# A change to a kernel

A Trainium2 kernel in raw Bass. Each change is traced through the code before it is run; then its result is given, and at the end why.

## The inputs

The reference program's inputs, by name, type and shape:

~~~text
x: float32 [8, 128, 128]
ctx_2048: float32 [8, 128, 256]
itok_Bx1_68_817: int32 [8, 1]
L0_attn_ln_gamma: float32 [128]
L0_attn_ln_beta: float32 [128]
L0_attn_Wq: float32 [128, 1024]
L0_attn_Wk: float32 [128, 1024]
L0_attn_Wv: float32 [128, 1024]
L0_attn_Wo: float32 [1024, 128]
L0_xattn_b: float32 [128]
L0_ffn_router_w: float32 [8, 128]
L0_ffn_gate_w: float32 [8, 256, 128]
L0_ffn_up_w: float32 [8, 256, 128]
L0_ffn_down_w: float32 [8, 128, 256]
~~~

## The kernel

This version passes the check below. Parts that the changes do not touch are left out, as marked.

~~~python
from contextlib import ExitStack
import concourse.bass as bass
from concourse import mybir
F32 = mybir.dt.float32
F32R = mybir.dt.float32r
BF16 = mybir.dt.bfloat16
F16 = mybir.dt.float16
I32 = mybir.dt.int32
ALU = mybir.AluOpType
ACT = mybir.ActivationFunctionType
AX_X = mybir.AxisListType.X
SIZE = {F32: 4, F32R: 4, BF16: 2, F16: 2, I32: 4}
P = 128
B = 8
D = 128
H = 16
DH = 64
HU = 4
UB = H // HU
NU = B * UB
GB = 2
NG = B // GB
TG = H // 2
NT = NG * TG
XH = D // H
PARTS = 3
KROWS = PARTS * PARTS * XH
KMAX = KROWS + 2 * PARTS
KALL = KMAX + PARTS
VC = PARTS * XH + 1
EPS = 1e-5
E = 8
FI = 256
NTOK = B * P
NF = NG * E
PT_LAG, PV_LAG = 2, 3
TAIL = UB - 1 + PV_LAG
XLEAD = 2 * UB
XS = NU - XLEAD
ST_LAG = XLEAD
PX_LAG = ST_LAG + 2
XTAIL = UB - 1 + PX_LAG
X2T = XTAIL + 4
ROUTE = XTAIL + 6
SX_ALT = XLEAD + 2 * (TAIL - UB + 1)
EL_DVE = 16
W0 = NU - UB
F0 = NU + UB * 2
STEPS = F0 + NF + 3
assert UB * (GB - 1) + X2T + 1 < XLEAD + 2 * (F0 - NU)
def x_items(n):
    if n < XS:
        return ()
    return (n - XS,) if n < NU else (XLEAD + 2 * (n - NU), XLEAD + 2 * (n - NU) + 1)
def mask_parts():
    import numpy as np
    rest, out = np.float32(-1e12), []
    for _ in range(PARTS):
        top = np.array([rest], np.float32).view(np.uint32) & np.uint32(0xFFFF0000)
        out.append(float(top.view(np.float32)[0]))
        rest = np.float32(rest - np.float32(out[-1]))
    assert rest == 0
    return out
def decoder_layer(nc, x_in, ctx_in, seq_len, gamma, beta, wq, wk, wv, wo, key_bias, router_w, gate_w, up_w,
                  down_w, out):
    stack = ExitStack()
    with stack:
        sem = lambda name: stack.enter_context(nc.semaphore(name))
        KB = 1024
        base = (nc.sbuf_base + 63) // 64 * 64
        ARENA = 207 * KB
        stack.enter_context(nc.sbuf_tensor("arena", [P, ARENA // 4 + 16], F32))
        def at(name, kb, shape, dt=F32):
            n = SIZE[dt]
            for size in shape[1:]:
                n *= size
            assert kb * KB + n <= ARENA, name
            return nc.alloc_sbuf_tensor_at(name, shape, dt, offset=base + int(kb * KB))
        def shelf(kb, end):
            cur = [kb * KB]
            def put(name, shape, dt=F32):
                n = SIZE[dt]
                for size in shape[1:]:
                    n *= size
                t = nc.alloc_sbuf_tensor_at(name, shape, dt, offset=base + cur[0])
                cur[0] += (n + 31) // 32 * 32
                assert cur[0] <= end * KB, name
                return t
            return put
        X = at("X", 0, [P, B, D])
# ... lines 91 to 94 left out
        CV = at("CV", 16, [P, B, D])
        QP = at("QP", 20, [P, H, NTOK], BF16)
        KP = at("KP", 52, [P, H, NTOK], BF16)
# ... lines 98 to 103 left out
        VP = at("VP", 180, [P, 3, HU * D])
        EX = at("EX", 186, [P, 3, HU * P])
        PTs = at("PTs", 192, [P, 3, HU * P])
        WK = at("WK", 132, [P, H * DH])
        WQ = at("WQ", 136, [P, H * DH])
        WV = at("WV", 140, [P, H * DH])
        WKT = at("WKT", 144, [P, 8, D])
        WVT = at("WVT", 164, [P, 8, D])
        WQBD = at("WQBD", 168, [P, 8, 2, D])
        WOBD = at("WOBD", 186, [P, 8, 2, D])
        XHAT = at("XHAT", 20, [P, B, D])
        XTF = at("XTF", 24, [D, NTOK])
        put = shelf(52, 84)
        CK = put("CK", [P, B, D])
        CKT = put("CKT", [P, B, D])
        KR = put("KR", [D, P])
        KT = put("KT", [D, 2, PARTS, P], BF16)
        BROW = put("BROW", [1, P])
        BRES = put("BRES", [1, P])
        BPT = put("BPT", [1, PARTS, P], BF16)
        SLI = put("SLI", [B, 1], I32)
        SLF = put("SLF", [B, 1])
        KIX = put("KIX", [B, P])
        MPT = put("MPT", [B, PARTS, P], BF16)
        put = shelf(116, 132)
        XV = put("XV", [P, B, H, VC], BF16)
        E32 = put("E32", [P, 2, HU * P])
        PXS = put("PXS", [P, 2, H, VC])
        NMX2 = put("NMX2", [P, 2, H])
        MXT = put("MXT", [H, 2, PARTS, P], BF16)
        MR = put("MR", [H, P])
        WTE = put("WTE", [P, GB, E])
        EH = at("EH", 172, [P, 4, HU * P], F16)
        EL = at("EL", 176, [P, 4, HU * P], F16)
        WH = [at("WGh", 148, [D, E, FI], F32R), at("WUh", 132, [D, E, FI], F32R)]
        WL = [at("WGl", 156, [D, E, FI], F32R), at("WUl", 140, [D, E, FI], F32R)]
        WD = at("WD", 164, [P, E, 2, D])
        GRAW = at("GRAW", 84, [P, 2 * E, D])
        URAW = at("URAW", 92, [P, 2 * E, D])
        DRAW = at("DRAW", 100, [P, E, 2, P])
        X2Th = at("X2Th", 84, [D, NG, GB * P], F32R)
        X2Tl = at("X2Tl", 88, [D, NG, GB * P], F32R)
        SG = at("SG", 92, [P, 2, 2, GB * P])
        HT = at("HT", 96, [P, 2, 2, GB * P])
        Z = at("Z", 100, [P, B, D])
        OUT = at("OUT", 104, [P, B, D])
        put = shelf(108, 116)
        LG, PR, EQ, HOT1, HOT2, WT = (put(n, [P, NG, GB, E]) for n in ("LG", "PR", "EQ", "HOT1", "HOT2", "WT"))
        ROWS = put("ROWS", [P, 8, GB])
        NUM = put("NUM", [P, D])
        XR = put("XR", [P, H])
        put = shelf(198, 207)
        ID = put("ID", [P, P])
        ONES = put("ONES", [P, P], BF16)
        Y = put("Y", [P, 2, D])
        QT = put("QT", [P, 2, PARTS, P], BF16)
        QR = put("QR", [D, P])
        QTN = put("QTN", [P, D])
        GBC = put("GBC", [P, 2])
        HALF = put("HALF", [P, B])
        NMX = put("NMX", [P, 4, HU])
        SUM = put("SUM", [P, 4, HU])
        RCP = put("RCP", [P, 4, HU])
        BST = put("BST", [P, B, 6])
        BMV = put("BMV", [P, B, 2])
        VE = put("VE", [P, B])
        RS = put("RS", [P, B])
        TST = put("TST", [P, 6])
        TMV = put("TMV", [P, 2, 2])
        TVE = put("TVE", [P, 2])
        TRS = put("TRS", [P, 2])
        RW = put("RW", [D, E])
        RWh = put("RWh", [D, E], F32R)
        RWl = put("RWl", [D, E], F32R)
        bank = [stack.enter_context(nc.psum_tensor(f"bank{i}", [P, 512], F32)) for i in range(8)]
        T_BANK, V_BANK, S_BANK, PT_BANK, ACC = 0, 1, (2, 3), 4, 6
        G_BANK, U_BANK, ST_BANK, PX_BANK, SX_BANK, Y_BANK = 0, 1, (2, 3), 4, 5, 6
        sx_bank = lambda x: bank[Y_BANK] if SX_ALT <= x < SX_ALT + 12 and x % 2 else bank[SX_BANK]
        TURNED = bank[7][:, 0:P]
        MX_T = bank[7][0:H, P:2 * P]
        ROUTER = bank[7][:, 2 * P:2 * P + GB * E]
        dram = lambda name, shape, dt: nc.dram_tensor(name, shape, dt, kind="Internal").ap()
        k_rows = dram("k_rows", [PARTS, PARTS, XH * H, NTOK], BF16)
        q_rows = dram("q_rows", [B, PARTS, PARTS, XH * H, P], BF16)
        m_rows = dram("m_rows", [B, PARTS * H, P], BF16)
# ... lines 189 to 203 left out
        m_out = [sem(f"m_out{b}") for b in range(B)]
        m_in = [sem(f"m_in{b}") for b in range(B)]
# ... lines 206 to 210 left out
        def due(n, first, every, count):
            i, off = divmod(n - first, every)
            return i if off == 0 and 0 <= i < count else None
        k_step = lambda b: 2 * b + 3
        q_step = lambda b: UB * b + TAIL + 2
        by_dve = lambda m: m < EL_DVE and m % 2 == 1
        def el_done(m):
            mine = by_dve(m)
            return s["el_dve" if mine else "el_pool"], sum(by_dve(i) == mine for i in range(m + 1))
        @block.sync
        def _(sp):
# ... lines 222 to 235 left out
            def keys_out(b):
                sp.wait_ge(s["kt_done"], b + 1)
                for i in range(PARTS):
                    sp.dma_start(k_rows[i].rearrange("j r k -> r j k")[:, :, b * P:(b + 1) * P],
                                 KT[:, b % 2, :, :]).then_inc(k_out[b % 2], 16)
            def queries(b):
                sp.wait_ge(s["qt_done"], b + 1)
                for j in range(PARTS):
                    sp.dma_start(q_rows[b].rearrange("i j r q -> j r i q")[j], QT[:, b % 2, :, :]).then_inc(q_out[b], 16)
                sp.wait_ge(q_out[b], 16 * PARTS)
                sp.dma_start(QP[0:KROWS, :, b * P:(b + 1) * P],
                             q_rows[b].rearrange("i j (d h) q -> (i j d) h q", h=H)).then_inc(q_in[b], 16)
            def keys_in():
                for i in range(2):
                    sp.wait_ge(k_out[i], 16 * PARTS * B // 2)
                sp.wait_ge(s["rows_out"], 32)
                sp.dma_start(KP[0:KROWS, :, :],
                             k_rows.rearrange("i j (d h) k -> (i j d) h k", h=H)).then_inc(s["kp_in"], 16)
                sp.dma_start(KP[KROWS:KROWS + PARTS, :, :].rearrange("r h (b k) -> r (h b) k", k=P),
                             bias_rows[:, None, :].broadcast_to([PARTS, H * B, P])).then_inc(s["kp_in"], 16)
                for b in range(B):
                    sp.dma_start(KP[KROWS + PARTS:KMAX, :, b * P:(b + 1) * P],
                                 mask_rows[b, :, None, :].broadcast_to([PARTS, H, P])).then_inc(s["kp_in"], 16)
                sp.dma_start(KP[KMAX:KALL, :, :].rearrange("r h (b k) -> r (h b) k", k=P),
                             ONES[0:PARTS, None, :].broadcast_to([PARTS, H * B, P])).then_inc(s["kp_in"], 16)
            sp.wait_ge(s["ones_ready"], 1)
            sp.wait_ge(s["xtl_done"], 2)
            sp.dma_start(QP[KROWS:KMAX, :, :].rearrange("r h (b q) -> r (h b) q", q=P),
                         ONES[0:KMAX - KROWS, None, :].broadcast_to([KMAX - KROWS, H * B, P])).then_inc(s["one_rows"], 16)
            for n in range(STEPS):
                if (b := due(n, k_step(0), 2, B)) is not None:
                    keys_out(b)
                    if b == B - 1:
                        keys_in()
                if (b := due(n, q_step(0), UB, B)) is not None:
                    queries(b)
                if n == TG * (NG - 1):
                    sp.wait_ge(s["t_full"], NT)
                    sp.dma_start(GRAW[:, :, :], gate_w.rearrange("e (c p) h -> p (e c) h", p=P)).then_inc(s["gate_in"], 16)
                    sp.dma_start(URAW[:, :, :], up_w.rearrange("e (c p) h -> p (e c) h", p=P)).then_inc(s["up_in"], 16)
                if n == NU + 2:
                    sp.wait_ge(s["v_full"], NU)
                    sp.dma_start(DRAW[:, :, :, :], down_w.rearrange("e h (c i) -> h e c i", c=2)).then_inc(s["down_in"], 16)
                for x in x_items(n):
                    if (b := due(x, UB, UB, B)) is not None:
                        sp.wait_ge(s["mt_done"], b + 1)
                        sp.dma_start(m_rows[b].rearrange("(p h) q -> h p q", h=H), MXT[:, b % 2, :, :]).then_inc(m_out[b], 16)
                        sp.wait_ge(m_out[b], 16)
                        sp.dma_start(QP[KMAX:KALL, :, b * P:(b + 1) * P],
                                     m_rows[b].rearrange("(p h) q -> p h q", h=H)).then_inc(m_in[b], 16)
                if (grp := due(n, F0 + E + 1, E, NG)) is not None:
                    for b in range(GB * grp, GB * grp + GB):
                        sp.wait_ge(s["out_ready"], b + 1)
                        sp.dma_start(out[b], OUT[:, b, :]).then_inc(s["stored"], 16)
            sp.wait_ge(s["stored"], 16 * B)
        @block.gpsimd
        def _(pool):
            g = nc.gpsimd
            chain = [0]
            def link(ins):
                chain[0] += 1
                ins.then_inc(s["pool_link"], 1)
                pool.wait_ge(s["pool_link"], chain[0])
# ... lines 299 to 319 left out
            def deviation(i):
                pool.wait_ge(s["var_ready"], i + 1)
                g.tensor_tensor(TRS[:, i % 2:i % 2 + 1], TVE[:, i % 2:i % 2 + 1], HALF[:, 0:1],
                                ALU.pow).then_inc(s["rstd_ready"], 1)
            for n in range(STEPS):
                if (b := due(n, TAIL, UB, B)) is not None:
                    deviation(b)
                if n < NU:
                    pool.wait_ge(s["sum_recip"], n + 1)
                    e = EX[:, n % 3, :].rearrange("q (h k) -> q h k", h=HU)
# ... lines 330 to 334 left out
                if n == XS:
                    pool.wait_ge(s["s_full"], TG * (NG - 1))
                    g.memset(XV[:, :, :, VC - 1:VC].rearrange("k b h c -> k (b h) c"), 1.0)
                    g.iota(WTE[:, :, :], pattern=[[0, GB], [-1, E]], base=E, channel_multiplier=0,
                           allow_small_or_imprecise_dtypes=True).then_inc(s["consts"], 1)
                for x in x_items(n):
                    if (b := due(x, UB, UB, B)) is not None:
                        pool.wait_ge(s["mxr_done"], b + 1)
                        link(g.tensor_copy(MXT[:, b % 2, 1, :], MR[:, :]))
                        g.tensor_tensor(MXT[:, b % 2, 2, :], MR[:, :], MXT[:, b % 2, 1, :], ALU.subtract).then_inc(s["mt_done"], 1)
                    m = x - ST_LAG
                    if 0 <= m < NU and not by_dve(m):
# ... lines 347 to 351 left out
                    if (b := due(x, XTAIL, UB, B)) is not None:
# ... lines 353 to 358 left out
                        link(g.tensor_tensor(num, num, part(0), ALU.add))
                    if (b := due(x, XTAIL + 1, UB, B)) is not None:
                        num = NUM[:, :].rearrange("q (h d) -> q h d", h=H)
                        pool.wait_ge(s["num_done"], b + 1)
# ... lines 363 to 366 left out
                        g.tensor_tensor(Y[:, b % 2, :], NUM[:, :], X1[:, b, :], ALU.add).then_inc(s["sums_added"], 1)
                    if (b := due(x, XTAIL + 2, UB, B)) is not None:
                        deviation(B + b)
                if (grp := due(n, F0 + E + 1, E, NG)) is not None:
                    pool.wait_ge(s["last_var"], grp + 1)
                    gb = slice(GB * grp, GB * grp + GB)
                    g.tensor_tensor(RS[:, gb], VE[:, gb], HALF[:, gb], ALU.pow).then_inc(s["last_rstd"], 1)
        @block.scalar
        def _(act):
# ... lines 376 to 380 left out
            def setup(i, out_ap, then):
                act.wait_ge(s["setup_full"], i + 1)
                a.activation(out_ap, sbank(i)[:, :], ACT.Copy).then_inc(then, 1)
            def t_high(t):
                grp, pair = divmod(t, TG)
                act.wait_ge(s["t_full"], t + 1)
                b_ = bank[t % 2] if t < TG else bank[T_BANK]
                a.activation(Th[:, grp % 2, :, 2 * pair:2 * pair + 2, :].rearrange("d b h k -> d h b k"),
                             b_[:, :].rearrange("d (h b k) -> d h b k", h=2, b=GB), ACT.Copy).then_inc(s["th_done"], 1)
            for i in range(2):
                setup(K0 + i, WKT[:, 4 * i:4 * i + 4, :], set_done[K0 + i])
            for i in range(2):
                act.wait_ge(s["xtf_done"], i + 1)
                a.activation(XTh[:, 512 * i:512 * i + 512], XTF[:, 512 * i:512 * i + 512], ACT.Copy).then_inc(s["xth_done"], 1)
            for i in range(4):
                setup(M0 + i, Mh[:, 4 * i:4 * i + 4, :], s["mh_done"])
            for i in range(2):
                setup(WV0 + i, WVT[:, 4 * i:4 * i + 4, :], set_done[WV0 + i])
            for i in range(4):
                t_high(2 * i)
                t_high(2 * i + 1)
                setup(O0 + i, Vh[:, 4 * i:4 * i + 4, :], s["oh_done"])
            values = lambda p: XV[:, :, :, p * XH:(p + 1) * XH].rearrange("k b h d -> k (b h) d")
            raw_values = CV[:, :, :].rearrange("k b (h d) -> k (b h) d", h=H)
            for n in range(STEPS):
                if n in (XS + 1, XS + 3):
                    part = (n - XS) // 2
                    if part:
                        act.wait_ge(s["v0_left"], 1)
                    else:
                        act.wait_ge(s["cv_in"], 16)
                        act.wait_ge(s["s_full"], TG * (NG - 1))
                    a.activation(values(part), raw_values, ACT.Copy).then_inc(s["value_part"], 1)
                if n + TG < NT:
                    t_high(n + TG)
                if n < NU:
                    act.wait_ge(s["max_done"], n + 1)
                    if n >= 3:
                        act.wait_ge(s["pt_full"], n - 2)
                    for j in range(HU):
                        ins = a.activation(EX[:, n % 3, j * P:(j + 1) * P], bank[S_BANK[n % 2]][:, j * P:(j + 1) * P],
                                           ACT.Exp, bias=NMX[:, n % 4, j:j + 1], accum_out=SUM[:, n % 4, j:j + 1])
                    ins.then_inc(s["exp_done"], 1)
                k = n - PT_LAG
                if 0 <= k < NU:
                    act.wait_ge(s["v_full"], k + 1)
                    if k >= 3:
                        act.wait_ge(s["pv_full"], k - 2)
                    a.activation(VP[:, k % 3, :], bank[V_BANK][:, :], ACT.Copy).then_inc(s["v_done"], 1)
                if (b := due(n, k_step(0), 2, B)) is not None:
                    act.wait_ge(s["kt_full"], b + 1)
                    if b >= 2:
                        act.wait_ge(k_out[b % 2], 16 * PARTS * (b // 2))
                    a.activation(KT[:, b % 2, 0, :], TURNED, ACT.Copy).then_inc(s["kh_done"], 1)
                if (b := due(n, q_step(0), UB, B)) is not None:
                    act.wait_ge(s["qt_full"], b + 1)
                    if b >= 2:
                        act.wait_ge(q_out[b - 2], 16 * PARTS)
                    a.activation(QT[:, b % 2, 0, :], TURNED, ACT.Copy, scale=float(XH) ** -0.5).then_inc(s["qh_done"], 1)
                f = n - F0
                if 0 <= f < NF:
                    act.wait_ge(s["g_full"], f + 1)
                    if f >= 2:
                        act.wait_ge(s["hu_done"], f - 1)
                    a.activation(SG[:, f % 2, :, :].rearrange("i c t -> i (c t)"), bank[G_BANK][:, :],
                                 ACT.Tanh, scale=0.5).then_inc(s["tanh_done"], 1)
                for x in x_items(n):
                    if (b := due(x, UB, UB, B)) is not None:
                        act.wait_ge(s["mt_full"], b + 1)
                        if b >= 2:
                            act.wait_ge(m_out[b - 2], 16)
                        a.activation(MXT[:, b % 2, 0, :], MX_T, ACT.Copy).then_inc(s["mxh_done"], 1)
                    if (b := due(x, XTAIL, UB, B)) is not None:
                        act.wait_ge(s["px_full"], UB * b + UB)
                        if b >= 2:
                            act.wait_ge(s["sums_added"], b - 1)
                            act.wait_ge(s["num_done"], b - 1)
                        a.activation(PXS[:, b % 2, :, :].rearrange("q h c -> q (h c)"), bank[PX_BANK][:, 0:H * VC],
                                     ACT.Copy).then_inc(s["px_read"], 1)
                    m = x - ST_LAG
                    if 0 <= m < NU:
                        act.wait_ge(s["st_full"], m + 1)
                        if m >= 4:
# ... lines 464 to 466 left out
                        if m == 0:
                            act.wait_ge(s["s_full"], NU)
                        a.activation(EH[:, m % 4, :], bank[ST_BANK[m % 2]][:, :], ACT.Exp).then_inc(s["eh_done"], 1)
                        a.activation(E32[:, m % 2, :], bank[ST_BANK[m % 2]][:, :], ACT.Exp).then_inc(s["e32_done"], 1)
                    if (b := due(x, X2T, UB, B)) is not None:
                        act.wait_ge(s["x2t_full"], b + 1)
                        grp, half = divmod(b, GB)
                        if b == 0:
                            act.wait_ge(s["w_full"], UB)
                        a.activation(X2Th[:, grp, half * P:(half + 1) * P], TURNED, ACT.Copy).then_inc(s["x2h_done"], 1)
                    if (grp := due(x, UB * (GB - 1) + ROUTE, UB * GB, NG)) is not None:
                        act.wait_ge(s["router_read"], grp + 1)
                        a.activation(PR[:, grp, :, :], LG[:, grp, :, :], ACT.Exp).then_inc(s["route_exp"], 1)
                    if x == x_items(n)[0] and (w := due(n, W0, 1, 3 * UB)) is not None:
                        act.wait_ge(s["w_full"], w + 1)
                        es = slice(2 * (w % 4), 2 * (w % 4) + 2)
                        if w < 8:
                            a.activation(WH[w // 4][:, es, :], bank[T_BANK][:, :].rearrange("h (e i) -> h e i", e=2),
                                         ACT.Copy).then_inc(s["wh_done"], 1)
                        else:
                            a.activation(WD[:, es, :, :], bank[T_BANK][:, :].rearrange("i (e c h) -> i e c h", e=2, c=2),
                                         ACT.Copy, scale=0.5).then_inc(s["w_done"], 1)
        @block.vector
        def _(dve):
            v = nc.vector
            chain = [0]
            def mark(ins):
                chain[0] += 1
                ins.then_inc(s["dve_link"], 1)
            def link(ins):
                mark(ins)
                dve.wait_ge(s["dve_link"], chain[0])
# ... lines 499 to 528 left out
            def low_weights(i, item, high, low_):
                hs = slice(4 * i, 4 * i + 4)
                v.tensor_tensor(low_[:, hs, :], sbank(item)[:, :].rearrange("p (h d) -> p h d", h=4),
                                high[:, hs, :].bitcast(F32), ALU.subtract).then_inc(set_done[item], 1)
            def t_low(t):
                grp, pair = divmod(t, TG)
                dve.wait_ge(s["th_done"], t + 1)
                b_ = bank[t % 2] if t < TG else bank[T_BANK]
                to = lambda T: T[:, grp % 2, :, 2 * pair:2 * pair + 2, :].rearrange("d b h k -> d h b k")
                v.tensor_tensor(to(Tl), b_[:, :].rearrange("d (h b k) -> d h b k", h=2, b=GB), to(Th).bitcast(F32),
                                ALU.subtract).then_inc(s["tl_done"], 1)
# ... lines 540 to 554 left out
            def statistics(i, y):
                link(v.bn_stats(TST[:, :], y))
                link(v.bn_aggr(TMV[:, i % 2, :], TST[:, :]))
                v.tensor_scalar(TVE[:, i % 2:i % 2 + 1], TMV[:, i % 2, 1:2], EPS, None, ALU.add).then_inc(s["var_ready"], 1)
            def normalise(i, to, y):
                dve.wait_ge(s["rstd_ready"], i + 1)
                return v.tensor_scalar(to, y, TMV[:, i % 2, 0:1], TRS[:, i % 2:i % 2 + 1], ALU.subtract, ALU.mult)
            def route(grp, part):
                q = grp
                row = lambda i: ROWS[:, i, :]
                wide = lambda i: ROWS[:, i, :, None].broadcast_to([P, GB, E])
                pr, eq, lg = PR[:, q, :, :], EQ[:, q, :, :], LG[:, q, :, :]
                hots = HOT1[:, q, :, :], HOT2[:, q, :, :]
                dve.wait_ge(s["dve_link"], chain[0])
                if part == 0:
                    dve.wait_ge(s["router_full"], GB * (grp + 1))
                    router = ROUTER.rearrange("t (b e) -> t b e", b=GB)
                    link(v.tensor_reduce(row(0), router, axis=AX_X, op=ALU.max))
                    v.tensor_tensor(lg, router, wide(0), ALU.subtract).then_inc(s["router_read"], 1)
                elif part == 1:
                    dve.wait_ge(s["route_exp"], grp + 1)
                    link(v.tensor_reduce(row(1), pr, axis=AX_X, op=ALU.add))
                    link(v.reciprocal(row(2), row(1)))
                    mark(v.tensor_tensor(pr, pr, wide(2), ALU.mult))
                elif part in (2, 3):
                    k = part - 2
                    src = lg if k else pr
                    dve.wait_ge(s["consts"], 1)
                    link(v.tensor_reduce(row(3 + k), src, axis=AX_X, op=ALU.max))
                    link(v.tensor_tensor(eq, src, wide(3 + k), ALU.is_equal))
                    link(v.tensor_tensor(eq, eq, WTE[:, :, :], ALU.mult))
                    link(v.tensor_reduce(row(5), eq, axis=AX_X, op=ALU.max))
                    if k == 0:
                        link(v.tensor_tensor(hots[0], eq, wide(5), ALU.is_equal))
                        mark(v.scalar_tensor_tensor(lg, hots[0], -2.0, pr, ALU.mult, ALU.add))
                    else:
                        mark(v.tensor_tensor(hots[1], eq, wide(5), ALU.is_equal))
                else:
                    mark(v.tensor_tensor(row(6), row(3), row(4), ALU.add))
                    link(v.tensor_tensor(eq, hots[0], hots[1], ALU.add))
                    mark(v.reciprocal(row(7), row(6)))
                    link(v.tensor_tensor(eq, eq, pr, ALU.mult))
                    v.tensor_tensor(WT[:, q, :, :], eq, wide(7), ALU.mult).then_inc(s["weights_ready"], 1)
            def scores_max(x):
                b, u = unit(x)
                if u == 0 and b >= 2:
                    dve.wait_ge(s["mt_full"], b - 1)
                dve.wait_ge(s["sx_full"], x + 1)
                v.tensor_reduce(NMX2[:, b % 2, HU * u:HU * u + HU],
                                sx_bank(x)[:, :].rearrange("q (h k) -> q h k", h=HU),
                                axis=AX_X, op=ALU.max, negate=True).then_inc(s["maxx_done"], 1)
            def x_item(x):
                m = x - ST_LAG - 1
                if 0 <= m < NU and by_dve(m):
                    dve.wait_ge(s["e32_done"], m + 1)
                    if m >= 4:
                        dve.wait_ge(s["px_full"], m - 3)
                    v.tensor_tensor(EL[:, m % 4, :], E32[:, m % 2, :], EH[:, m % 4, :],
                                    ALU.subtract).then_inc(s["el_dve"], 1)
                if 0 <= x < NU:
                    scores_max(x)
                if (b := due(x, UB, UB, B)) is not None:
                    dve.wait_ge(s["mxh_done"], b + 1)
                    if b:
                        dve.wait_ge(s["mt_done"], b)
                    v.tensor_tensor(MR[:, :], MX_T, MXT[:, b % 2, 0, :], ALU.subtract).then_inc(s["mxr_done"], 1)
                if (b := due(x, XTAIL + 1, UB, B)) is not None:
                    dve.wait_ge(s["px_read"], b + 1)
                    if b:
                        dve.wait_ge(s["sums_added"], b)
                    v.reciprocal(XR[:, :], PXS[:, b % 2, :, VC - 1]).then_inc(s["num_done"], 1)
                if (b := due(x, XTAIL + 2, UB, B)) is not None:
                    dve.wait_ge(s["sums_added"], b + 1)
                    statistics(B + b, Y[:, b % 2, :])
                if (b := due(x, XTAIL + 3, UB, B)) is not None:
                    normalise(B + b, X2[:, b, :], Y[:, b % 2, :]).then_inc(s["x2_normed"], 1)
                if (b := due(x, X2T + 1, UB, B)) is not None:
                    grp, half = divmod(b, GB)
                    dve.wait_ge(s["x2h_done"], b + 1)
                    c = slice(half * P, (half + 1) * P)
                    v.tensor_tensor(X2Tl[:, grp, c], TURNED, X2Th[:, grp, c].bitcast(F32),
                                    ALU.subtract).then_inc(s["x2l_done"], 1)
                for part in range(5):
                    if (grp := due(x, UB * (GB - 1) + ROUTE + part, UB * GB, NG)) is not None:
                        route(grp, part)
            for n in range(STEPS):
                if n < NU:
                    dve.wait_ge(s["s_full"], n + 1)
                    v.tensor_reduce(NMX[:, n % 4, :], bank[S_BANK[n % 2]][:, :].rearrange("q (h k) -> q h k", h=HU),
                                    axis=AX_X, op=ALU.max, negate=True).then_inc(s["max_done"], 1)
                if n + TG < NT:
                    t_low(n + TG)
                k = n - PT_LAG
                if 0 <= k < NU:
                    dve.wait_ge(s["pt_full"], k + 1)
                    if k >= 3:
                        dve.wait_ge(s["pv_full"], k - 2)
                    v.tensor_copy(PTs[:, k % 3, :], bank[PT_BANK][:, :]).then_inc(s["pt_done"], 1)
                if (b := due(n, TAIL + 1, UB, B)) is not None:
                    normalise(b, X1[:, b, :], Y[:, b % 2, :])
# ... lines 655 to 658 left out
                if (b := due(n, TAIL, UB, B)) is not None:
# ... lines 660 to 662 left out
                    statistics(b, Y[:, b % 2, :])
                if (b := due(n, q_step(0), UB, B)) is not None:
                    dve.wait_ge(s["qh_done"], b + 1)
                    v.scalar_tensor_tensor(QR[:, :], TURNED, float(XH) ** -0.5, QT[:, b % 2, 0, :], ALU.mult,
                                           ALU.subtract).then_inc(s["q_read"], 1)
                    dve.wait_ge(s["q_read"], b + 1)
                    link(v.tensor_copy(QT[:, b % 2, 1, :], QR[:, :]))
                    v.tensor_tensor(QT[:, b % 2, 2, :], QR[:, :], QT[:, b % 2, 1, :], ALU.subtract).then_inc(s["qt_done"], 1)
                if (b := due(n, k_step(0), 2, B)) is not None:
# ... lines 672 to 674 left out
                    v.tensor_tensor(KR[:, :], TURNED, KT[:, b % 2, 0, :], ALU.subtract).then_inc(s["kr_done"], 1)
                if n in (XS + 1, XS + 3):
                    part = (n - XS) // 2
                    dve.wait_ge(s["value_part"], part + 1)
                    values = lambda p: XV[:, :, :, p * XH:(p + 1) * XH].rearrange("k b h d -> k (b h) d")
                    raw_values = CV[:, :, :].rearrange("k b (h d) -> k (b h) d", h=H)
                    v.tensor_tensor(values(2) if part else raw_values, raw_values, values(part),
                                    ALU.subtract).then_inc(s["vparts_ready" if part else "v0_left"], 1)
                if n < NU:
                    dve.wait_ge(s["exp_done"], n + 1)
                    v.reciprocal(RCP[:, n % 4, :], SUM[:, n % 4, :]).then_inc(s["sum_recip"], 1)
                items = x_items(n)
                f = n - F0
                if 0 <= f < NF:
                    dve.wait_ge(s["tanh_done"], f + 1)
                    gated = SG[:, f % 2, :, :].rearrange("i c t -> i (c t)")
                    v.scalar_tensor_tensor(gated, gated, 1.0, bank[G_BANK][:, :], ALU.add, ALU.mult).then_inc(s["gated"], 1)
                if items:
                    x_item(items[0])
                if (w := due(n, W0, 1, 2 * UB)) is not None:
                    dve.wait_ge(s["wh_done"], w + 1)
                    es = slice(2 * (w % 4), 2 * (w % 4) + 2)
                    v.tensor_tensor(WL[w // 4][:, es, :], bank[T_BANK][:, :].rearrange("h (e i) -> h e i", e=2),
                                    WH[w // 4][:, es, :].bitcast(F32), ALU.subtract).then_inc(s["w_done"], 1)
                if 0 <= f < NF:
                    dve.wait_ge(s["gated"], f + 1)
                    dve.wait_ge(s["u_full"], f + 1)
                    if f >= 2:
                        dve.wait_ge(s["dn_full"], f - 1)
                    v.tensor_tensor(HT[:, f % 2, :, :].rearrange("i c t -> i (c t)"), bank[U_BANK][:, :], gated,
                                    ALU.mult).then_inc(s["hu_done"], 1)
                if items[1:]:
                    x_item(items[1])
                f = n - F0 - 1
                if 0 <= f < NF:
# ... lines 710 to 720 left out
                    ins.then_inc(s["y_acc"], 1)
                if (grp := due(n, F0 + E, E, NG)) is not None:
                    dve.wait_ge(s["y_acc"], E * (grp + 1))
                    bs = range(GB * grp, GB * grp + GB)
# ... lines 725 to 730 left out
                    v.tensor_scalar(VE[:, bs[0]:bs[0] + GB], BMV[:, bs[0]:bs[0] + GB, 1], EPS, None,
                                    ALU.add).then_inc(s["last_var"], 1)
                if (grp := due(n, F0 + E + 1, E, NG)) is not None:
                    dve.wait_ge(s["last_rstd"], grp + 1)
                    for b in range(GB * grp, GB * grp + GB):
# ... lines 736 to 738 left out
        def _(pe):
            mm = nc.tensor.matmul
            turn = nc.tensor.transpose
            def split_mm(out_ap, ah, al, bh, bl):
                mm(out_ap, ah, bh, start=True, stop=False)
                mm(out_ap, ah, bl, start=False, stop=False)
                return mm(out_ap, al, bh, start=False, stop=True)
            pe.wait_ge(s["ident"], 1)
            def room(i):
                if i >= 4:
                    j = i - 4
                    if X0 <= j < X0 + 2:
                        pe.wait_ge(s["xtf_done"], j - X0 + 1)
                    else:
                        pe.wait_ge(set_done[j], 1)
            def transposes(i, src):
                room(i)
                for j in range(4):
                    ins = turn(sbank(i)[:, j * P:(j + 1) * P], src(j), ID[:, :])
                ins.then_inc(s["setup_full"], 1)
            def weight_product(i0, i, wt, bd):
                room(i0 + i)
                for j in range(2):
                    c = 2 * i + j
                    ins = mm(sbank(i0 + i)[:, 2 * D * j:2 * D * (j + 1)], wt[:, c, :],
                             bd[:, c, :, :].rearrange("p j d -> p (j d)"), start=True, stop=True)
                ins.then_inc(s["setup_full"], 1)
            def t_product(t):
                grp, pair = divmod(t, TG)
                pe.wait_ge(s["xtl_done"], grp // 2 + 1)
                if t < TG:
                    b_ = bank[t % 2]
                    pe.wait_ge(set_done[M0 + pair // 2], 1)
                    if t >= 2:
                        pe.wait_ge(s["tl_done"], t - 1)
                else:
                    b_ = bank[T_BANK]
                    pe.wait_ge(s["tl_done"], t)
                c = slice(grp * GB * P, (grp + 1) * GB * P)
                for j in range(2):
                    h = 2 * pair + j
                    ins = split_mm(b_[:, GB * P * j:GB * P * (j + 1)], Mh[:, h, :], Ml[:, h, :], XTh[:, c], XTl[:, c])
                ins.then_inc(s["t_full"], 1)
            def x_item(n, x):
                if (b := due(x, UB, UB, B)) is not None:
                    pe.wait_ge(s["maxx_done"], UB * (b + 1))
                    if b:
                        pe.wait_ge(s["mxr_done"], b)
                    pe.wait_ge(s["q_read"], sum(q_step(i) <= n for i in range(B)))
                    x2_before = sum(UB * i + X2T < x for i in range(B))
                    if x2_before:
                        pe.wait_ge(s["x2l_done"], x2_before)
                        if x2_before // GB:
                            pe.wait_ge(s["router_read"], x2_before // GB)
                    turn(MX_T, NMX2[:, b % 2, :], ID[:, :]).then_inc(s["mt_full"], 1)
                if 0 <= x < NU:
                    b, u = unit(x)
                    c = slice(b * P, (b + 1) * P)
                    if x == 0:
                        pe.wait_ge(s["kp_in"], 16 * (3 + B))
                        pe.wait_ge(s["one_rows"], 16)
                        pe.wait_ge(set_done[15], 1)
                    elif SX_ALT < x <= SX_ALT + 12:
# ... lines 802 to 807 left out
                    for j in range(HU):
                        h = HU * u + j
                        ins = mm(sx_bank(x)[:, j * P:(j + 1) * P], QP[0:KMAX, h, c], KP[0:KMAX, h, c], start=True, stop=True)
                    ins.then_inc(s["sx_full"], 1)
                m = x - ST_LAG
                if 0 <= m < NU:
                    b, u = unit(m)
                    c = slice(b * P, (b + 1) * P)
                    if m < 2:
                        pe.wait_ge(s["exp_done"], NU - 1 + m)
                    else:
                        pe.wait_ge(s["e32_done"], m - 1)
                    pe.wait_ge(m_in[b], 16)
                    for j in range(HU):
                        h = HU * u + j
                        ins = mm(bank[ST_BANK[m % 2]][:, j * P:(j + 1) * P], KP[0:KALL, h, c], QP[0:KALL, h, c], start=True, stop=True)
                    ins.then_inc(s["st_full"], 1)
                m = x - PX_LAG
                if 0 <= m < NU:
                    b, u = unit(m)
                    pe.wait_ge(*el_done(m))
                    if u == 0:
# ... lines 830 to 834 left out
                        else:
                            pe.wait_ge(s["pt_done"], NU)
                    for j in range(HU):
                        h = HU * u + j
# ... lines 839 to 841 left out
                    ins.then_inc(s["px_full"], 1)
                if (b := due(x, X2T, UB, B)) is not None:
                    pe.wait_ge(s["x2_normed"], b + 1)
                    pe.wait_ge(s["mxr_done"], sum(UB * (i + 1) <= x for i in range(B)))
                    if b:
                        pe.wait_ge(s["x2l_done"], b)
                        if b // GB:
                            pe.wait_ge(s["router_read"], b // GB)
                    else:
                        pe.wait_ge(s["q_read"], B)
                    turn(TURNED, X2[:, b, :], ID[:, :]).then_inc(s["x2t_full"], 1)
                if (b := due(x, X2T + 2, UB, B)) is not None:
                    grp, half = divmod(b, GB)
                    pe.wait_ge(s["x2l_done"], b + 1)
                    pe.wait_ge(s["rw_split"], 2)
                    if grp:
                        pe.wait_ge(s["router_read"], grp)
                    c = slice(half * P, (half + 1) * P)
                    split_mm(ROUTER[:, half * E:(half + 1) * E], X2Th[:, grp, c], X2Tl[:, grp, c],
                             RWh[:, :], RWl[:, :]).then_inc(s["router_full"], 1)
            def expert_in(f, gu):
                grp, e = divmod(f, E)
                if e == 0:
                    pe.wait_ge(s["x2l_done"], GB * (grp + 1))
                if f == 0:
                    pe.wait_ge(s["w_done"], 3 * UB)
                    pe.wait_ge(s["v_done"], NU)
                else:
                    pe.wait_ge(s["hu_done" if gu else "gated"], f)
                for i in range(2):
                    ic = slice(i * P, (i + 1) * P)
                    ins = split_mm(bank[(G_BANK, U_BANK)[gu]][:, i * GB * P:(i + 1) * GB * P], WH[gu][:, e, ic],
                                   WL[gu][:, e, ic], X2Th[:, grp, :], X2Tl[:, grp, :])
                ins.then_inc(s["u_full" if gu else "g_full"], 1)
# ... lines 876 to 899 left out
            for n in range(STEPS):
                if n < NU:
                    b, u = unit(n)
                    c = slice(b * P, (b + 1) * P)
                    grp = b // GB
                    if n < 2:
                        pe.wait_ge(set_done[12 + n], 1)
                    else:
                        pe.wait_ge(s["exp_done"], n - 1)
                    pe.wait_ge(s["tl_done"], TG * grp + 2 * u + 2)
                    t_of = lambda T: T[:, grp % 2, b % GB, HU * u:HU * u + HU, :].rearrange("d h k -> d (h k)")
                    split_mm(bank[S_BANK[n % 2]][:, :], XTh[:, c], XTl[:, c], t_of(Th), t_of(Tl)).then_inc(s["s_full"], 1)
                if n + TG < NT:
                    t_product(n + TG)
                k = n - PT_LAG
                if 0 <= k < NU:
                    b, u = unit(k)
                    c = slice(b * P, (b + 1) * P)
                    if k == 0:
                        pe.wait_ge(s["tl_done"], TG)
                    else:
                        pe.wait_ge(s["v_done"], k)
# ... lines 922 to 932 left out
                k = n - PV_LAG
                if 0 <= k < NU:
                    b, u = unit(k)
                    pe.wait_ge(s["pt_done"], k + 1)
                    pe.wait_ge(s["v_done"], k + 1)
                    if u == 0 and b:
                        pe.wait_ge(s["y_added"], b)
                    for j in range(HU):
                        ins = mm(bank[ACC][:, 0:D], PTs[:, k % 3, j * P:(j + 1) * P], VP[:, k % 3, j * D:(j + 1) * D],
                                 start=u == 0 and j == 0, stop=u == UB - 1 and j == HU - 1)
                    ins.then_inc(s["pv_full"], 1)
                if (b := due(n, k_step(0), 2, B)) is not None:
                    if b:
                        pe.wait_ge(s["kr_done"], b)
                    else:
                        pe.wait_ge(s["ck_turned"], 1)
                    q_before = sum(q_step(i) < n for i in range(B))
                    if q_before:
                        pe.wait_ge(s["q_read"], q_before)
                    turn(TURNED, CKT[:, b, :], ID[:, :]).then_inc(s["kt_full"], 1)
                if (b := due(n, q_step(0), UB, B)) is not None:
                    pe.wait_ge(s["x_normed"], b + 1)
                    pe.wait_ge(s["kr_done"], sum(k_step(i) <= n for i in range(B)))
                    if b:
                        pe.wait_ge(s["q_read"], b)
                    mx_before = sum(UB * (i + 1) < (x_items(n) or (0,))[0] for i in range(B))
                    if mx_before:
                        pe.wait_ge(s["mxr_done"], mx_before)
                    turn(TURNED, QTN[:, :], ID[:, :]).then_inc(s["qt_full"], 1)
                items = x_items(n)
                f = n - F0
                if 0 <= f < NF:
                    expert_in(f, 0)
                if items:
                    x_item(n, items[0])
                if (w := due(n, W0, 1, 3 * UB)) is not None:
                    if w == 0:
                        pe.wait_ge(s["tl_done"], NT)
                    else:
                        pe.wait_ge(s["w_done"], w)
                    pe.wait_ge(s[("gate_in", "up_in", "down_in")[w // 4]], 16)
                    for j in range(4):
                        if w < 8:
# ... lines 976 to 980 left out
                if 0 <= f < NF:
                    expert_in(f, 1)
                if items[1:]:
                    x_item(n, items[1])
                f = n - F0 - 1
                if 0 <= f < NF:
# ... lines 987 to 998 left out
_INS = ["x", "ctx_2048", "itok_Bx1_68_817", "L0_attn_ln_gamma", "L0_attn_ln_beta", "L0_attn_Wq", "L0_attn_Wk",
        "L0_attn_Wv", "L0_attn_Wo", "L0_xattn_b", "L0_ffn_router_w", "L0_ffn_gate_w", "L0_ffn_up_w", "L0_ffn_down_w"]
def kernel(**inputs):
# ... lines 1002 to 1006 left out
    for name in _INS:
        a = np.ascontiguousarray(inputs[name])
        arrays[f"in_{name}"] = a
        args.append(nc.dram_tensor(f"in_{name}", a.shape, mybir.dt.from_np(a.dtype), kind="ExternalInput").ap())
    args.append(nc.dram_tensor("out_0", (B, P, D), F32, kind="ExternalOutput").ap())
# ... lines 1012 to 1015 left out
~~~

## The check

Each version is built for the chip and then run in the instruction-level simulator with its race detector on. The run must end, and the outputs must be finite and agree with the reference within bounds. A version can fail by a data race, a semaphore race, a deadlock, NaN or inf, wrong values, a read of memory that it has not written, or a refusal by the build. The simulator fills memory that was never written with NaN and refuses most reads of bytes that still belong to an earlier tile. The race detector takes semaphore waits and drains, with what follows from them, as order. Queue order serves between TensorE's matmuls and transposes, except in the row-tile case below; on another engine it does not order a compute instruction's write after an earlier compute instruction's read, whatever the distance. It also counts as data races, when nothing orders them, two engines on one PSUM bank and 32-partition quadrant, reads included; two matmuls from different row tiles of one tiling mode into one bank and quadrant; and two Pool instructions in which different Q7 cores both read or both write the same 16 partitions, the cores being counted from each operand's start partition. A wait on an engine's compute instruction covers its earlier compute instructions. Most reads of SBUF or PSUM bytes last written under another tensor's name are refused, padding included.

## Change 1, to the kernel above

~~~diff
--- before.py
+++ after.py
@@ -40,8 +40,8 @@
 ST_LAG = XLEAD
 PX_LAG = ST_LAG + 2
 XTAIL = UB - 1 + PX_LAG
-X2T = XTAIL + 4
-ROUTE = XTAIL + 6
+X2T = XTAIL + 5
+ROUTE = XTAIL + 8
 SX_ALT = XLEAD + 2 * (TAIL - UB + 1)
 EL_DVE = 16
 W0 = NU - UB
@@ -279,10 +279,8 @@
                 for x in x_items(n):
                     if (b := due(x, UB, UB, B)) is not None:
                         sp.wait_ge(s["mt_done"], b + 1)
-                        sp.dma_start(m_rows[b].rearrange("(p h) q -> h p q", h=H), MXT[:, b % 2, :, :]).then_inc(m_out[b], 16)
-                        sp.wait_ge(m_out[b], 16)
-                        sp.dma_start(QP[KMAX:KALL, :, b * P:(b + 1) * P],
-                                     m_rows[b].rearrange("(p h) q -> p h q", h=H)).then_inc(m_in[b], 16)
+                        for p in range(PARTS):
+                            sp.dma_start(QP[KMAX + p:KMAX + p + 1, :, b * P:(b + 1) * P], MXT[0:H, b % 2, p, :]).then_inc(m_in[b], 16)
                 if (grp := due(n, F0 + E + 1, E, NG)) is not None:
                     for b in range(GB * grp, GB * grp + GB):
                         sp.wait_ge(s["out_ready"], b + 1)
@@ -400,6 +398,12 @@
                 t_high(2 * i)
                 t_high(2 * i + 1)
                 setup(O0 + i, Vh[:, 4 * i:4 * i + 4, :], s["oh_done"])
+            def maxima_high(x):
+                if (b := due(x, UB, UB, B)) is not None:
+                    act.wait_ge(s["mt_full"], b + 1)
+                    if b >= 2:
+                        act.wait_ge(m_in[b - 2], 16 * PARTS)
+                    a.activation(MXT[:, b % 2, 0, :], MX_T, ACT.Copy).then_inc(s["mxh_done"], 1)
             values = lambda p: XV[:, :, :, p * XH:(p + 1) * XH].rearrange("k b h d -> k (b h) d")
             raw_values = CV[:, :, :].rearrange("k b (h d) -> k (b h) d", h=H)
             for n in range(STEPS):
@@ -413,6 +417,8 @@
                     a.activation(values(part), raw_values, ACT.Copy).then_inc(s["value_part"], 1)
                 if n + TG < NT:
                     t_high(n + TG)
+                if XS <= n < NU:
+                    maxima_high(n - XS)
                 if n < NU:
                     act.wait_ge(s["max_done"], n + 1)
                     if n >= 3:
@@ -445,11 +451,8 @@
                     a.activation(SG[:, f % 2, :, :].rearrange("i c t -> i (c t)"), bank[G_BANK][:, :],
                                  ACT.Tanh, scale=0.5).then_inc(s["tanh_done"], 1)
                 for x in x_items(n):
-                    if (b := due(x, UB, UB, B)) is not None:
-                        act.wait_ge(s["mt_full"], b + 1)
-                        if b >= 2:
-                            act.wait_ge(m_out[b - 2], 16)
-                        a.activation(MXT[:, b % 2, 0, :], MX_T, ACT.Copy).then_inc(s["mxh_done"], 1)
+                    if n >= NU:
+                        maxima_high(x)
                     if (b := due(x, XTAIL, UB, B)) is not None:
                         act.wait_ge(s["px_full"], UB * b + UB)
                         if b >= 2:
@@ -635,13 +638,16 @@
                     v.tensor_tensor(X2Tl[:, grp, c], TURNED, X2Th[:, grp, c].bitcast(F32),
                                     ALU.subtract).then_inc(s["x2l_done"], 1)
                 for part in range(5):
-                    if (grp := due(x, UB * (GB - 1) + ROUTE + part, UB * GB, NG)) is not None:
+                    if (grp := due(x, UB * (GB - 1) + ROUTE + (part + 1) // 2, UB * GB, NG)) is not None:
                         route(grp, part)
             for n in range(STEPS):
                 if n < NU:
                     dve.wait_ge(s["s_full"], n + 1)
                     v.tensor_reduce(NMX[:, n % 4, :], bank[S_BANK[n % 2]][:, :].rearrange("q (h k) -> q h k", h=HU),
                                     axis=AX_X, op=ALU.max, negate=True).then_inc(s["max_done"], 1)
+                items = x_items(n)
+                if items and n < NU:
+                    x_item(items[0])
                 if n + TG < NT:
                     t_low(n + TG)
                 k = n - PT_LAG
@@ -683,13 +689,12 @@
                 if n < NU:
                     dve.wait_ge(s["exp_done"], n + 1)
                     v.reciprocal(RCP[:, n % 4, :], SUM[:, n % 4, :]).then_inc(s["sum_recip"], 1)
-                items = x_items(n)
                 f = n - F0
                 if 0 <= f < NF:
                     dve.wait_ge(s["tanh_done"], f + 1)
                     gated = SG[:, f % 2, :, :].rearrange("i c t -> i (c t)")
                     v.scalar_tensor_tensor(gated, gated, 1.0, bank[G_BANK][:, :], ALU.add, ALU.mult).then_inc(s["gated"], 1)
-                if items:
+                if items and n >= NU:
                     x_item(items[0])
                 if (w := due(n, W0, 1, 2 * UB)) is not None:
                     dve.wait_ge(s["wh_done"], w + 1)
@@ -784,7 +789,7 @@
                     pe.wait_ge(s["maxx_done"], UB * (b + 1))
                     if b:
                         pe.wait_ge(s["mxr_done"], b)
-                    pe.wait_ge(s["q_read"], sum(q_step(i) <= n for i in range(B)))
+                    pe.wait_ge(s["q_read"], sum(q_step(i) < n + (n >= NU) for i in range(B)))
                     x2_before = sum(UB * i + X2T < x for i in range(B))
                     if x2_before:
                         pe.wait_ge(s["x2l_done"], x2_before)
@@ -817,7 +822,7 @@
                         pe.wait_ge(s["exp_done"], NU - 1 + m)
                     else:
                         pe.wait_ge(s["e32_done"], m - 1)
-                    pe.wait_ge(m_in[b], 16)
+                    pe.wait_ge(m_in[b], 16 * PARTS)
                     for j in range(HU):
                         h = HU * u + j
                         ins = mm(bank[ST_BANK[m % 2]][:, j * P:(j + 1) * P], KP[0:KALL, h, c], QP[0:KALL, h, c], start=True, stop=True)
@@ -850,10 +855,11 @@
                     else:
                         pe.wait_ge(s["q_read"], B)
                     turn(TURNED, X2[:, b, :], ID[:, :]).then_inc(s["x2t_full"], 1)
-                if (b := due(x, X2T + 2, UB, B)) is not None:
+                if (b := due(x, X2T + 3, UB, B)) is not None:
                     grp, half = divmod(b, GB)
                     pe.wait_ge(s["x2l_done"], b + 1)
                     pe.wait_ge(s["rw_split"], 2)
+                    pe.wait_ge(s["mxr_done"], min(B, (x - 1) // UB))
                     if grp:
                         pe.wait_ge(s["router_read"], grp)
                     c = slice(half * P, (half + 1) * P)
@@ -909,6 +915,9 @@
                     pe.wait_ge(s["tl_done"], TG * grp + 2 * u + 2)
                     t_of = lambda T: T[:, grp % 2, b % GB, HU * u:HU * u + HU, :].rearrange("d h k -> d (h k)")
                     split_mm(bank[S_BANK[n % 2]][:, :], XTh[:, c], XTl[:, c], t_of(Th), t_of(Tl)).then_inc(s["s_full"], 1)
+                items = x_items(n)
+                if items and n < NU:
+                    x_item(n, items[0])
                 if n + TG < NT:
                     t_product(n + TG)
                 k = n - PT_LAG
@@ -955,15 +964,14 @@
                     pe.wait_ge(s["kr_done"], sum(k_step(i) <= n for i in range(B)))
                     if b:
                         pe.wait_ge(s["q_read"], b)
-                    mx_before = sum(UB * (i + 1) < (x_items(n) or (0,))[0] for i in range(B))
+                    mx_before = sum(UB * (i + 1) < (x_items(n) or (0,))[0] + (n < NU) for i in range(B))
                     if mx_before:
                         pe.wait_ge(s["mxr_done"], mx_before)
                     turn(TURNED, QTN[:, :], ID[:, :]).then_inc(s["qt_full"], 1)
-                items = x_items(n)
                 f = n - F0
                 if 0 <= f < NF:
                     expert_in(f, 0)
-                if items:
+                if items and n >= NU:
                     x_item(n, items[0])
                 if (w := due(n, W0, 1, 3 * UB)) is not None:
                     if w == 0:
~~~

### Trace

1. The hunks, in order.
- Constants: `X2T` 17 to 18, `ROUTE` 19 to 21.
- SP: the bounce through `m_rows`/`m_out` becomes three SBUF-to-SBUF DMAs, `MXT[0:H, b % 2, p, :]` to one row of `QP`, each adding 16 to `m_in[b]`.
- ACT: the copy of `MX_T` becomes `maxima_high`. For 24 <= n < 32 it runs before the exp, later it stays in the item loop. Its reuse wait is on `m_in[b-2]` at 48.
- DVE: route parts go to offsets (part+1)//2, that is 0, 1, 1, 2, 2. `x_item` moves up to just after the row maximum for n < 32.
- PE: the `q_read` count before `MX_T` changes, `m_in` becomes 48, the router product moves from `X2T + 2` to `X2T + 3` with an `mxr_done` wait, `x_item` moves up for n < 32, and `mx_before` gains `(n < NU)`.

2. Numbers: UB=4, B=8, NU=32, XLEAD=8, XS=24, XTAIL=13, F0=40. For n=24..31, x=n-24; after that n carries x=8+2(n-32) and the next. The assert gives 4+18+1=23 < 8+16=24, so it holds.

3. Do the new DMAs find their data, and is reuse guarded? Each moves 16x128 bf16 elements: 16 partitions of `MXT` into 16 runs of one `QP` partition. The destination is [1,16,128] and the source [16,128]; the counts agree, and the Trainium skill does not say whether leading ones must match. Both sides keep the partition in dim 0. SP waits `mt_done`, which Pool raises after its linked part 1 and part 2. Pool itself waits `mxr_done`, which follows `mxh_done`, so all three parts are ordered. Three completions of 16 make 48 on a semaphore private to b, and both waiters ask for 48. The DMA page requires the full increment, and only the full total is waited for. This closes.

4. Does the early `x_item` stall for n < 32? At n=28, x=4: PE issues S(28), then waits `maxx_done` >= 4, given by DVE at n=27. `q_read` counts q_step(i)=4i+8 below 28, five of them; the fifth is done at n=24. `MX_T` is turned, ACT's `maxima_high(4)` gets `mt_full` >= 1 before its exp(28), and DVE gets `mxh_done` >= 1 after its own maximum of S(28). No wait there depends on exp(28) in a circle.

5. Is bank 7 kept apart at n=28, where q_step(5)=28 turns into `TURNED` after the item? `mx_before` = sum(4(i+1) < 4+1) = 1, so PE waits `mxr_done` >= 1, DVE's last read of that `MX_T`. At n=32 the q transpose precedes x=8: `mx_before` counts 4 < 8, one, and the item then counts q_step < 33, seven `q_read`. Both directions are closed.

6. Now the shifted tail. `X2` is turned at x=18+4b: x=18, 22, 26. DVE gives `x2l_done` at x=19, 23, 27. The router product runs at x=21+4b: b=0 at x=21, b=1 at x=25. `route(0, 0)` runs on DVE at x = 4+21+0 = 25, and its `part == 0` branch begins with `dve.wait_ge(s["router_full"], GB * (grp + 1))`, i.e. 2.

7. First trip, x=18 (n=37): the transpose waits `mxr_done` >= 4 (items 4, 8, 12, 16) and `q_read` >= 8, the last at q_step(7)=36. At x=20 the maxima transpose b=4 has `x2_before` = 1 (18 < 20), and `x2l_done` >= 1 comes from x=19. 1 // 2 is 0, so no router wait. At x=21 the product for b=0 waits `x2l_done` >= 1 and `mxr_done` >= min(8, 20//4) = 5, which DVE raises at x=20. `router_full` becomes 1. These pass.

8. Middle trip, x=24, n=40, the first item of that step. `due(24, 4, 4, 8)` gives b=5, so PE enters the maxima transpose. `x2_before = sum(UB * i + X2T < x ...)` counts 18 and 22, so 2. `x2l_done` >= 2 comes from DVE at x=23. Then `if x2_before // GB:` is 1, and PE executes `pe.wait_ge(s["router_read"], x2_before // GB)` with 1. Who raises `router_read` to 1?

9. The only printed increment is in `route(grp, part == 0)`: the subtraction ending `.then_inc(s["router_read"], 1)`. For group 0 it is placed at DVE x=25 and requires `router_full` >= 2. The second `router_full` increment is the b=1 product at PE x=25, which PE issues after x=24. PE at x=24 therefore waits on DVE, whose release waits on PE at x=25. Does anything else on PE issue that product earlier? The product has one place, `due(x, X2T + 3, UB, B)`, inside the same `x_item`, and items run in order of x. The wait is placed in PE's own instruction stream, so PE cannot go past it.

10. Checked against the earlier constants: `X2T`=17 put the b=1 product at 17+2+4=23 and `route(0, 0)` at 4+19=23. At x=24 the count was also 2, but the product was already issued. The move to 25 crosses the x=24 wait, whose text did not change. `x2_before` uses the turn's own position, while the router product now trails it by three items.

11. The other places, briefly. Route parts 1 and 2 fall in one item at x=26, and `route` opens with `dve.wait_ge(s["dve_link"], chain[0])`, which orders them. ACT's `PR` exp stays at x=25, after `router_read`, before part 1. The later `X2` transposes at x=26 would ask for `router_read` >= 1 after x=25, which is sound. Left-out lines in PE's `x_item` concern the scores bank and the PX products; the verdict does not need them.

12. Ranking: the shape form in step 3 is the only build question, and nothing printed supports a refusal. No unordered access was found before n=40. The circle at x=24 depends on no schedule: PE stays at `router_read` >= 1 while DVE stays at `router_full` >= 2. The forecast is a deadlock.

Verdict before the run: it deadlocks (chance of passing: 4 in 100).

### Result

The version deadlocked.

~~~text
DeadlockException: Deadlock detected!
simulate(): machine quiescent with 10 timeline(s) still parked — deadlock:
  Core 0: DVE waits for PE, PE waits for DVE.
  Core 0: DVE is stuck at I-2127 (TensorReduce, kernel.py:606): sx_full (Sem163) is 24 and must be >= 25. PE I-4361 (Matmult, kernel.py:815) would add 1, but comes 5 instructions after I-4355, where PE is stuck; 7 more instructions would add to it.
  Core 0: PE is stuck at I-4355 (Matmult, kernel.py:798): router_read (Sem182) is 0 and must be >= 1. DVE I-2142 (TensorTensor, kernel.py:576) would add 1, but comes 9 instructions after I-2127, where DVE is stuck; 3 more instructions would add to it.
  Core 0: PL is stuck at I-539 (TensorCopy, kernel.py:341): mxr_done (Sem167) is 5 and must be >= 6. DVE I-2130 (TensorTensor, kernel.py:623) would add 1, but comes 2 instructions after I-2127, where DVE is stuck; 2 more instructions would add to it.
  Core 0: ACT is stuck at I-1233 (EventSemaphore, just before kernel.py:406): mt_full (Sem165) is 5 and must be >= 6. PE I-4355 (Matmult, kernel.py:798) would add 1, but PE is stuck at it; 2 more instructions would add to it.
  Core 0: SP is stuck at I-279 (DMACopy, kernel.py:283): mt_done (Sem168) is 5 
~~~

## Trying a fix

Steps 8 and 9 found this circle: PE I-4355 needs `router_read` 1, DVE I-2142 lies behind I-2127. At x=32 the same line would ask 2 before x=33. Counting only `route` part 0 items already passed cures both. The message's SP line is cut.

~~~diff
--- before.py
+++ after.py
@@ -794,6 +794,7 @@
                     if x2_before:
                         pe.wait_ge(s["x2l_done"], x2_before)
-                        if x2_before // GB:
-                            pe.wait_ge(s["router_read"], x2_before // GB)
+                        routed = sum(UB * (GB - 1) + ROUTE + UB * GB * i < x for i in range(NG))
+                        if routed:
+                            pe.wait_ge(s["router_read"], routed)
                     turn(MX_T, NMX2[:, b % 2, :], ID[:, :]).then_inc(s["mt_full"], 1)
                 if 0 <= x < NU:
~~~

Reads fall at x = 25, 33, 41, 49, so the maxima transposes at 24, 28 and 32 ask for 0, 1 and 1. At 24 and 32 the group's read still waits for a later product on PE, so bank 7 stays ordered. The `X2` transposes at 26, 34 and 42 already ask only for passed reads. The risk is a hidden fault in left-out lines after n=40, where the first run never arrived. Chance of passing: 87 in 100.

The patched version passed the check.

The run confirms that one changed count removes the circle and that no fault showed after n = 40; the patched version was not run on a chip. It cures the fault, adds no order and gives up nothing of the change. The counts `b // GB` and `grp` before the `X2` transpose and the router product need no mending. The hunks of change 1 passed together, so none is proven by itself.

## Why change 1 failed

The deciding rule comes from the code: an in-order engine must not wait on something that depends on its own later instruction. A reader of `ROUTER` needs guarding only once the products it reads have been issued. Before the change, the last product of the group and the read came one item before the wait: at x = 23 for the wait at x = 24, and at x = 31 for the wait at x = 32. A chip would hang too; the Trainium skill's debugging page lists unsatisfiable semaphore waits as a cause of hangs.

The trace in hindsight. Steps 8 and 9 decided it, and the message confirms PE's end of the circle.

Step 12 is wrong in "DVE stays at `router_full` >= 2": DVE is parked earlier, at `sx_full` 24 of 25, because those matmuls follow the transpose that holds PE. Step 11 is wrong in "ACT's `PR` exp stays at x=25": under the old `ROUTE` of 19 it was at 23, and the change moved it to 25.

The shape doubt in step 3 is settled: the program was built, and the patched version passed with these DMAs in it. The trace did not reach x = 32, where the same line would have asked for 2 before the read at x = 33.

To carry over. When a change delays a producer by some items, recount every wait that depends on it, above all one whose target is computed from the position of another item, as `x2_before` is from that of the `X2` transpose. Check that the awaited increment does not depend on an instruction that the waiting engine issues later.
